# A change to a kernel

A Trainium2 kernel in raw Bass. Each change is traced through the code before it is run; then its result is given, and at the end why.

## The inputs

The reference program's inputs, by name, type and shape:

~~~text
x: float32 [4, 512, 512]
ctx_1024: float32 [4, 512, 256]
L0_attn_weight_qkv: float32 [768, 512]
L0_attn_weight_proj: float32 [512, 512]
L0_xattn_in_proj_w: float32 [512, 256]
L0_xattn_conv_w: float32 [512, 4]
L0_xattn_conv_b: float32 [512]
L0_xattn_x_proj_w: float32 [48, 512]
L0_xattn_dt_proj_w: float32 [512, 16]
L0_xattn_dt_proj_b: float32 [512]
L0_xattn_A_log: float32 [512, 16]
L0_xattn_D: float32 [512]
L0_ffn_lut: float32 [16]
L0_ffn_gate_idx: int32 [1376, 512]
L0_ffn_up_idx: int32 [1376, 512]
L0_ffn_down_idx: int32 [512, 1376]
~~~

## The kernel

This version passes the check below. Parts that the changes do not touch are left out, as marked.

~~~python
import concourse.bass as bass
from concourse import mybir
from contextlib import ExitStack
S, L, H = 4, 512, 512
QT, HD = 4, 32
DM, DI, DS, DR, TAPS = 256, 512, 16, 16, 4
P = 128
LQ = L // S
ET = DI // P
HT = H // P
CR = 4
DR_RING = 8
# ... lines 13 to 20 left out
def decoder_kernel(nc, xT, x, ctxT, wqkvT, wpT, ipT, chan, xpT, dtT, lut, idx, ident_c, headsum_c, spread_c,
# ... lines 22 to 32 left out
    with top:
# ... lines 34 to 43 left out
        layer(nc, top, ident, banks, (stats, meanvar, vareps, rstd, shift, minus_half), xT, x, ctxT, wqkvT, wpT,
              ipT, chan, xpT, dtT, ident_c, x1_scratch, y_scratch, y2_scratch, c_scratch, lut, idx, x2_scratch,
              wd_scratch, w0_scratch, out)
def layer(nc, top, ident, banks, ln, xT, x, ctxT, wqkvT, wpT, ipT, chan, xpT, dtT, ident_c, x1_scratch,
          y_scratch, y2_scratch, c_scratch, lut, idx, x2_scratch, wd_scratch, w0_scratch, out):
# ... lines 49 to 94 left out
    with ffn_buffers as ctx:
        def sb(name, shape, dt=f32):
            return ctx.enter_context(nc.sbuf_tensor(name, shape, dt))
        table = sb("table", [P, 16])
        table_gap = sb("table_gap", [P, 8])
# ... lines 100 to 120 left out
        (ip_in, ch_in, ident_in, wqkv_in, wp_in, w_in, ctx_in, xT_in, x_in, negA_ready, setup_done, mask_ready, half_ready,
# ... lines 122 to 126 left out
         rstd_ready, mean_rstd_ready, shift_ready, x1_ready, c_stored, x1_out, y_out, ysum_out) = [sem(n) for n in (
# ... lines 128 to 132 left out
             "rstd_ready mean_rstd_ready shift_ready x1_ready c_stored x1_out y_out ysum_out").split()]
# ... lines 134 to 137 left out
        G0 = DS * S - DS // 2
        N_W = 3
        OWN_FROM = 3
        WARM = 4
        DOWN = (3, 2, 1)
        N_ROW = len(DOWN)
        nth = lambda s: S - 1 - s
        PV = [(i, j) for i in DOWN for j in range(i + 1)]
        N_PV = len(PV)
        pv_done = lambda i: sum(k + 1 for k in DOWN if k >= i)
        DT_JOBS = lambda m: [(kind, m, e + d) for e in (0, 2) for kind in ("dt", "expneg") for d in (0, 1)]
        RAMP_JOBS = ([("in", 0, et) for et in range(ET)] + [("kv", 0, s) for s in range(S - 1)] + [("xp", 0, 0)] + DT_JOBS(0)
                     + [("bt", 0, 0), ("kv", 0, 3), ("q", 0, 3)] + [("uT", 0, lc) for lc in range(S)]
                     + [("dT", 0, lc) for lc in range(S)] + [("q", 0, 2), ("q", 0, 1)])
        NEXT_AT = {(0, 0): ("in", 0), (0, 1): ("in", 1), (0, 2): ("in", 2), (0, 3): ("in", 3),
                   (4, 2): ("kv", 0), (4, 3): ("kv", 1), (6, 0): ("kv", 2), (6, 1): ("kv", 3),
                   (7, 1): ("uT", 2), (7, 2): ("uT", 3), (8, 0): ("dt", 0), (8, 1): ("dt", 1),
                   (10, 0): ("dt", 2), (10, 1): ("dt", 3), (12, 0): ("q", 3), (12, 1): ("q", 2), (12, 2): ("q", 1),
                   (12, 3): ("dT", 0), (13, 0): ("dT", 1), (13, 1): ("dT", 2), (13, 2): ("dT", 3)}
        ALSO_AT = {(4, 1): ("xp", 0), (6, 1): ("bt", 0), (7, 0): ("uT", 0)}
# ... lines 158 to 167 stand in the diff
            if (n, et) in att_at:
                out.append(("att", b, att_at[n, et]))
            if b + 1 < S:
                for table in (ALSO_AT, NEXT_AT, THEN_AT):
                    if (n, et) in table:
                        kind, i = table[n, et]
                        out.append((kind, b + 1, i))
                        if kind == "dt" and i % 2:
                            out += [("expneg", b + 1, i - 1), ("expneg", b + 1, i)]
            proj_at = PROJ_AT if b + 1 < S else LAST_PROJ_AT
            if (n, et) in proj_at:
                out.append(("proj", b, proj_at[n, et]))
            return out
        ORDERED = RAMP_JOBS + [job for b in range(S) for n in range(DS) for et in range(ET) for job in jobs_of(b, n, et)]
        N_RAMP = len(RAMP_JOBS)
        BANK = [at % 8 if at < N_RAMP else NB + at % (8 - NB) for at in range(len(ORDERED))]
        bank_of = lambda job: BANK[ORDERED.index(job)]
        def group_sum(g):
            if g >= G0:
                return ysum_out, ET * (g - G0) + ET
# ... lines 188 to 205 left out
        def bank_freed(job):
            at = ORDERED.index(job)
            before = [ORDERED[i] for i in range(at) if BANK[i] == BANK[at]]
# ... lines 209 to 236 left out
        first_table, first_gap, first_wait = flat_decay[:, 0:16], flat_decay[:, 16:24], flat_decay[:, 24:40]
        first_bit = lambda k: first_words.bitcast(u8).rearrange("p (n four) -> p n four", four=4)[:, :, k]
        FIRST_MUX = [(0, 1, 1), (2, 3, 1), (0, 2, 2), (4, 5, 1), (6, 7, 1), (4, 6, 2), (0, 4, 3)]
        first_idx_in, first_lut_in, first_gap_step, first_bits_step, first_leaf_ready, first_mux_ready, first_stored, first_in = [
            sem(n) for n in ("first_idx_in first_lut_in first_gap_step first_bits_step first_leaf_ready "
# ... lines 242 to 248 left out
        (gate_ready, gated, yT_out, x1y_ready, stat2_ready, mv2_ready, ve2_ready, rstd2_ready,
         shift2_ready, x2_ready, x2T_out, x2hi_ready, x2lo_ready, lut_in, gap_ready, bits_ready,
         spread_ready, diff_ready, leaf_ready, leaf7_ready, mux_ready, whi_ready, wlo_ready, wd_stored, gate_up_out, silu_ready,
         h_ready, wdhi_ready, wdlo_ready, hghi_ready, hglo_ready, group_step, hhi_ready, hlo_ready, down_out, x2_in,
         res4_ready, stat4_ready, mv4_ready, ve4_ready, rstd4_ready, shift4_ready, out_ready, stored) = [
             sem(n) for n in (
                 "gate_ready gated yT_out x1y_ready stat2_ready mv2_ready ve2_ready rstd2_ready "
                 "shift2_ready x2_ready x2T_out x2hi_ready x2lo_ready lut_in gap_ready bits_ready "
                 "spread_ready diff_ready leaf_ready leaf7_ready mux_ready whi_ready wlo_ready wd_stored gate_up_out silu_ready "
# ... lines 258 to 305 left out
        with nc.Block() as block:
            @block.sync
            def _(sp):
# ... lines 309 to 320 left out
                def load_x(c):
# ... lines 322 to 324 left out
                    elif c:
# ... lines 326 to 330 left out
                def repeat_c(g):
# ... lines 332 to 338 left out
                    sp.dma_start(crep[:, g % CR, :], c_scratch[m, n:n + 1, :].to_broadcast([P, L]))\
# ... lines 340 to 348 left out
                    sp.wait_ge(hc_ready, UN * m + 2 * ET)
                    sp.dma_start(y2_rows[:, m], group(DS * m + 1)).then_inc(odd_first, 16)
                def load_idx(kind, f):
                    first = 0 if kind == "gate_up" else 2 * H
                    par = side(kind, f)
                    sp.dma_start(idx_sb[:, par, 0:wide(kind)], idx[f, :, first:first + wide(kind)])\
                        .then_inc(idx_in[par], 16)
                def chunk_done(kind, f):
                    sp.wait_ge(mux_ready, nth_chunk(kind, f) * 7 + 7)
                def store_x2(b):
                    sp.wait_ge(x2_ready, b * 4 + 4)
                    sp.dma_start(x2_scratch[b].rearrange("(t p) h -> p t h", p=P), x1b[b]).then_inc(x2_out[b], 16)
                def store_wd(f):
                    chunk_done("down", f)
                    sp.dma_start(wd_scratch[f], w_down[:]).then_inc(wd_stored, 16)
                def load_row(b):
                    sp.wait_ge(*group_sum(DS * b + DS - 2))
# ... lines 366 to 371 stand in the diff
                sp.dma_start(first_words, idx[0, :, 0:2 * H]).then_inc(first_idx_in, 16)
                sp.dma_start(wqkv[:], wqkvT.rearrange("(t p) n -> p t n", p=P)).then_inc(wqkv_in, 16)
                load_ctx(1)
                sp.dma_start(wp[:], wpT.rearrange("(t p) n -> p t n", p=P)).then_inc(wp_in, 16)
                load_x(0)
                store_c(0)
                for g in range(CR - 1):
                    repeat_c(g)
                store_skip(0)
                for b in range(S):
                    for n in range(DS):
                        g = DS * b + n + CR - 1
                        if n == 0 and b == 0:
                            load_xT(1)
                        if n == 3 and b:
                            store_x1(b - 1)
                        if n == 2 and b + 2 < S:
                            load_ctx(b + 2)
                        if n == 5 and 0 < b < S - 1:
                            load_x(b)
                        if n == 13 and b == S - 2:
                            load_x(b + 1)
                        if n == 6 and b + 1 < S:
                            store_c(b + 1)
                        if n == 13 and b + 2 < S:
                            load_xT(b + 2)
                        if n == 13 and b + 1 < S:
                            store_skip(b + 1)
                        if g < DS * S:
                            repeat_c(g)
                        if n == 0 and b == 0:
                            sp.wait_ge(first_mux_ready, 7)
                            sp.dma_start(w0_scratch, first_leaf(0)).then_inc(first_stored, 16)
                        if n == 2:
                            store_first_odd(b)
# ... lines 407 to 415 stand in the diff
                sp.wait_ge(decay_ready, UNITS)
# ... lines 417 to 422 stand in the diff
                load_idx("down", 0)
                store_x2(0)
                store_x2(1)
                store_x2(2)
                store_x2(3)
                chunk_done(*SECOND)
                load_idx("gate_up", 2)
                with sp.Fori(0, LAST - 2) as f:
                    chunk_done("down", f)
                    load_idx("down", f + 1)
                    store_wd(f)
                    chunk_done("gate_up", f + 2)
                    load_idx("gate_up", f + 3)
                chunk_done("down", LAST - 2)
                load_idx("down", LAST - 1)
                store_wd(LAST - 2)
                chunk_done("gate_up", LAST)
# ... lines 440 to 463 left out
            def _(pe):
# ... lines 465 to 534 left out
                def do_job(job):
# ... lines 536 to 543 left out
                    elif kind == "kv":
                        project_kv(m, i, bank)
                    elif kind == "q":
                        project_q(m, i, bank)
                    elif kind == "xp":
                        x_proj(m, bank)
                    elif kind == "bt":
                        b_transposed(m, bank)
                    elif kind == "dt":
                        delta_mm(m, i, bank)
                    elif kind == "uT":
                        u_transposed(m, i, bank)
                    elif kind == "dT":
                        delta_transposed(m, i, bank)
                    elif kind == "att":
# ... lines 559 to 570 left out
                def state_summed(g, et):
                    if g == G0 and et == 0:
# ... lines 573 to 578 left out
                    mm(banks[:, NB + et, :], ident[:], state[:, g % GR, et, :], start=g == G0, stop=False)\
                        .then_inc(ysum_out, 1)
                def rest_summed():
                    pe.wait_ge(y_in[S - 1], 16)
                    for et in range(ET):
                        mm(banks[:, NB + et, :], ident[:], y_last[:, et, :], start=False, stop=True)\
                            .then_inc(ysum_out, 1)
# ... lines 586 to 592 left out
                for k in range(UNITS):
# ... lines 594 to 596 left out
                    if k // ET - 3 >= G0:
# ... lines 598 to 601 left out
                def y_over(k):
# ... lines 603 to 605 left out
                    elif k == S:
# ... lines 607 to 615 left out
                def x2_over(k):
                    b, lts = HALVES[k]
                    pe.wait_ge(x2_ready, 2 * k + 2)
                    if k % S:
                        pe.wait_ge(x2lo_ready, 2 * k)
                    for ht in range(HT):
                        for i, lt in enumerate(lts):
                            at = ht % 2 * 2 + i
                            last = nc.tensor.transpose(banks[:, x2T_bank(k, ht // 2), at * P:(at + 1) * P],
                                                       x1b[b][:, lt, ht * P:(ht + 1) * P], ident[:])
                        if ht % 2:
                            last.then_inc(x2T_out, 1)
                def gate_up(f, par, blocks=range(TB), first=False, halves=range(2)):
                    pe.wait_ge(wlo_ready, f + 1)
                    for tb in blocks:
                        if first:
                            pe.wait_ge(x2lo_ready, 4 + 4 * tb)
                            pe.wait_ge(x1y_ready, 8 + tb // 2 * 8)
                        else:
                            pe.wait_ge(h_ready, f * 4 - 3 + tb)
                        for w in halves:
                            for t in range(HT):
                                for n, (ws, xs) in enumerate(((0, 0), (0, 1), (1, 0))):
                                    last = mm(banks[:, 2 * tb + w, :], wgu[par][:, w, ws, t * P:(t + 1) * P],
                                              x2T[:, tb, xs, t, :],
                                              start=t == 0 and n == 0, stop=t == HT - 1 and n == 2)
                        if 1 in halves:
                            last.then_inc(gate_up_out, 1)
                y_over(0)
                rest_summed()
                y_over(1)
# ... lines 647 to 655 stand in the diff
                    gate_up(f + 1, 0)
                def down(bank, f, hi, lo):
                    rows = P if f < FT - 1 else FLAST
                    for n, (h, w) in enumerate(((hi, wd[0]), (hi, wd[1]), (lo, wd[0]))):
                        last = mm(banks[:, bank, :], h[0:rows], w[0:rows, f, :],
                                  start=f == 0 and n == 0, stop=f == FT - 1 and n == 2)
                    return last
                pe.wait_ge(h_ready, FT * 4)
                for f in range(FT):
                    pe.wait_ge(wdlo_ready, f + 1)
                    pe.wait_ge(hglo_ready, f + 1)
                    for t in range(GT):
                        last = down(t, f, *[hg[f % 2][s][:, t * P:(t + 1) * P] for s in range(2)])
                        if f == FT - 1:
                            last.then_inc(down_out, 1)
                    if f < FT - 1:
                        last.then_inc(group_step, 1)
                def four_tiles(t0, first=False):
                    for d in range(4):
                        pe.wait_ge(hlo_ready, t0 + d - GT + 1)
                        if not first:
                            pe.wait_ge(res4_ready, t0 + d - 3)
                        for f in range(FT):
                            last = down(4 + d, f, h_hi[d % 2][:, f, :], h_lo[d % 2][:, f, :])
                        last.then_inc(down_out, 1)
                four_tiles(GT, first=True)
                with pe.Fori(2 * GT, TT - 3, 4) as t0:
                    four_tiles(t0)
            @block.scalar
            def _(act):
                A = nc.scalar.activation
                act.dma_start(ch[:], chan).then_inc(ch_in, 16)
                act.dma_start(ident[:], ident_c).then_inc(ident_in, 16)
                act.dma_start(xp_w[:], xpT.rearrange("(t p) n -> p t n", p=P)).then_inc(w_in, 16)
# ... lines 690 to 696 stand in the diff
                    if et == 0 and m:
                        act.wait_ge(u_ready, ET * m)
                        act.wait_ge(delta_ready, ET * m)
                    act.wait_ge(inproj_out, ET * m + et + 1)
                    A(conv_in[:, et, :], banks[:, bank_of(("in", m, et)), :], ACT.Identity, bias=conv_b(et),
                      scale=conv_w(et, TAPS - 1)).then_inc(xp_ready, 1)
                def silu_u(m):
                    if m:
                        act.wait_ge(y_init, 16 * m)
                    for et in range(ET):
                        act.wait_ge(tap_ready, (TAPS - 1) * (ET * m + et + 1))
                        A(u[:, et, :], conv_in[:, et, :], ACT.Silu).then_inc(u_ready, 1)
                    nc.scalar.preload_act_table_set("natural_log_exp_and_others")
                def keep_kv(c, s):
                    if s == 0 and c:
                        act.wait_ge(pv_step, N_PV * c)
                        act.wait_ge(att_out, S * (c - 1) + att_nth(0) + 1)
                    act.wait_ge(kv_out, S * c + s + 1)
# ... lines 715 to 784 left out
                def decays(g):
                    m, n = divmod(g, DS)
                    for et in range(ET):
                        k = ET * g + et
                        if n == 0:
                            act.wait_ge(delta_ready, ET * m + et + 1)
                        if k == 0:
                            act.wait_ge(first_mux_ready, 7)
                        if k >= DR_RING:
                            act.wait_ge(scan_ready, k - DR_RING + 1)
                        A(decay[:, k % DR_RING, :], delta[m % 2][:, et, :], ACT.Exp, scale=negA[:, et, n:n + 1])\
                            .then_inc(decay_ready, 1)
# ... lines 797 to 799 left out
                for s in range(S - 1):
                    keep_kv(0, s)
                keep_bc(0)
                softplus_parts(0, (0, 1))
                softplus_parts(0, (2, 3))
                keep_bt(0)
                keep_kv(0, 3)
                keep_uT(0)
                decays(0)
                scale_input(0)
                scale_input(1)
                decays(1)
                exp_scores(0)
                skip_term(0)
                for b in range(S):
                    more = b + 1 < S
                    m = c = b + 1
                    for n in range(DS):
# ... lines 818 to 835 stand in the diff
                                    keep_in(m, et)
                            elif n == 2:
                                silu_u(m)
                            elif n == 4:
                                keep_bc(m)
                                keep_kv(c, 0)
                                keep_kv(c, 1)
                            elif n == 5:
                                keep_kv(c, 2)
                                keep_kv(c, 3)
                                keep_bt(m)
                            elif n == 6:
                                keep_uT(m)
                            elif n == 7:
                                softplus_parts(m, (0, 1))
                            elif n == 9:
                                softplus_parts(m, (2, 3))
                            elif n == 10:
                                skip_term(m)
                            elif n == 13:
# ... lines 856 to 863 left out
                def norm_apply(k):
                    b, lts = HALVES[k]
                    act.wait_ge(shift2_ready, k + 1)
                    for i, lt in enumerate(lts):
                        A(x1b[b][:, lt, :], x1b[b][:, lt, :], ACT.Identity, bias=shift[:, lt:lt + 1],
                          scale=rstd[:, lt:lt + 1]).then_inc(x2_ready, 1)
                def x2T_hi(k):
# ... lines 871 to 873 left out
                    elif h == 0:
# ... lines 875 to 880 left out
                def leaves(kind, f, js=range(7)):
# ... lines 882 to 884 left out
                    for j in js:
                        if j == 0:
                            if not first and kind == "gate_up":
                                act.wait_ge(wlo_ready, f)
                            elif not first:
                                act.wait_ge(wd_stored, f * 16)
                        elif j in LEAF_AFTER:
                            act.wait_ge(mux_ready, q * 7 + LEAF_AFTER[j])
                        elif not (kind == "gate_up" and isinstance(f, int) and f == 1):
                            act.wait_ge(mux_ready, q * 7 - 7 + LEAF_AFTER_LAST[j])
                        A(buffer(LEAF_ROLE[j], kind, parity), bit_of(0, kind, parity), ACT.Identity,
                          bias=table[:, 2 * j:2 * j + 1], scale=table_gap[:, j:j + 1]).then_inc(leaf_ready, 1)
                def high_part(f, par):
                    if isinstance(f, int) and f == 0:
                        act.wait_ge(first_in, 16)
                    else:
                        act.wait_ge(mux_ready, nth_chunk("gate_up", f) * 7 + 7)
                    if not isinstance(f, int) or f >= 2:
                        act.wait_ge(gate_up_out, f * 4 - 4)
                    A(wgu[par][:, :, 0, :], w_gu[:], ACT.Copy).then_inc(whi_ready, 1)
                def silus(f, tb):
                    act.wait_ge(gate_up_out, f * 4 + tb + 1)
                    if not isinstance(f, int) or f or tb >= 2:
                        act.wait_ge(h_ready, f * 4 + tb - 1)
                    A(silu[:, tb % 2, :], banks[:, 2 * tb, :], ACT.Silu).then_inc(silu_ready, 1)
                early, late = range(4), range(4, 7)
                gates(0)
                gates(1)
                gates(2)
# ... lines 914 to 929 stand in the diff
                high_part(1, 1)
                def tile(f, par):
                    leaves("down", f)
                    if not isinstance(f, int):
                        silus(f, 0)
                    leaves("gate_up", f + 2, early)
                    if not isinstance(f, int):
                        silus(f, 1)
                    leaves("gate_up", f + 2, late)
                    silus(f, 2)
                    silus(f, 3)
                    high_part(f + 2, par)
                tile(0, 0)
                with act.Fori(1, LAST - 2, 2) as f:
                    tile(f, 1)
                    tile(f + 1, 0)
                for f in (LAST - 1, LAST):
# ... lines 947 to 967 left out
            def _(dve):
                V = nc.vector
                def earlier_taps(m, et):
                    dve.wait_ge(xp_ready, ET * m + et + 1)
                    for back in range(1, TAPS):
                        if back > 1:
                            dve.wait_ge(tap_ready, (TAPS - 1) * (ET * m + et) + back - 1)
                        V.scalar_tensor_tensor(conv_in[:, et, back:], banks[:, bank_of(("in", m, et)), 0:L - back],
                                               conv_w(et, TAPS - 1 - back), conv_in[:, et, back:], ALU.mult, ALU.add)\
                            .then_inc(tap_ready, 1)
                def head_products(c, i):
# ... lines 979 to 987 left out
                    V.tensor_tensor(buf[:, 0:i + 1, :].rearrange("p j (t d) -> p j t d", d=P),
                                    banks[:, bank_of(("q", c, i)), :].rearrange("p (t d) -> p t d", d=P).unsqueeze(1)
                                    .to_broadcast(shape),
                                    kv[:, 0:i + 1, 0:P].unsqueeze(2).to_broadcast(shape), ALU.mult)\
# ... lines 992 to 1009 left out
                def softplus(m, pair):
# ... lines 1011 to 1018 left out
                    for et in pair:
                        dve.wait_ge(rounded_ready, ET * m + et + 1)
                        V.tensor_tensor(t(et), t(et), full(et), ALU.subtract).then_inc(rest_ready, 1)
# ... lines 1022 to 1028 left out
                def du_product(m, lc):
                    dve.wait_ge(uT_ready, S * m + lc + 1)
                    dve.wait_ge(deltaT_out, S * m + lc + 1)
                    V.tensor_tensor(duT[m % 2][:, lc, :], banks[:, bank_of(("dT", m, lc)), :], duT[m % 2][:, lc, :],
                                    ALU.mult)\
# ... lines 1034 to 1046 left out
                def scan(k):
# ... lines 1048 to 1054 left out
                    if on_vector(g, et):
                        V.tensor_tensor_scan(banks[:, k % NB, :], decay[:, k % DR_RING, :], banks[:, k % NB, :], 0.0,
                                             ALU.mult, ALU.add).then_inc(scan_kept, 1)
                        dve.wait_ge(scan_kept, own_count(g))
                        dve.wait_ge(crep_in[g % CR], 16 * (g // CR) + 16)
                        V.tensor_tensor(state[:, g % GR, et, :], banks[:, k % NB, :], crep[:, g % CR, :], ALU.mult)\
                            .then_inc(scan_ready, 1)
                        return
                    V.tensor_tensor_scan(state[:, g % GR, et, :], decay[:, k % DR_RING, :], banks[:, k % NB, :], 0.0,
                                         ALU.mult, ALU.add).then_inc(scan_ready, 1)
                def spread_bits(kind, f):
# ... lines 1066 to 1068 left out
                    V.tensor_scalar(words, words, float(SPREAD), None, ALU.mult).then_inc(spread_ready, 1)
# ... lines 1070 to 1091 left out
                def gate_y(b):
# ... lines 1093 to 1098 left out
                    if b == S - 1:
                        for et in range(ET):
                            dve.wait_ge(ysum_out, ET * (DS * S - G0) + et + 1)
                            V.tensor_tensor(yb[b][:, et, :], banks[:, NB + et, :], gate[b][:, et, :], ALU.mult)\
                                .then_inc(gated, 1)
                    else:
                        V.tensor_tensor(yb[b], yb[b], gate[b], ALU.mult).then_inc(gated, 1)
# ... lines 1106 to 1124 left out
                def norm_shift(k):
                    cols = slice(HALVES[k][1][0], HALVES[k][1][-1] + 1)
                    dve.wait_ge(rstd2_ready, k + 1)
                    V.scalar_tensor_tensor(shift[:, cols], meanvar[:, cols, 0], -1.0, rstd[:, cols],
                                           ALU.mult, ALU.mult).then_inc(shift2_ready, 1)
                def x2T_lo(k):
# ... lines 1131 to 1133 left out
                    for j in range(2):
                        dve.wait_ge(x2hi_ready, 2 * k + j + 1)
                        V.tensor_tensor(x2T[:, b, 1, 2 * j:2 * j + 2, h * 2 * P:(h + 1) * 2 * P],
                                        banks[:, x2T_bank(k, j), :].rearrange("p (t n) -> p t n", t=2),
                                        x2T[:, b, 0, 2 * j:2 * j + 2, h * 2 * P:(h + 1) * 2 * P].bitcast(f32),
                                        ALU.subtract).then_inc(x2lo_ready, 1)
                def inner(f, tb):
                    dve.wait_ge(silu_ready, f * 4 + tb + 1)
                    V.tensor_tensor(hT[:, f, tb * 512:(tb + 1) * 512], silu[:, tb % 2, :],
                                    banks[:, 2 * tb + 1, :], ALU.mult).then_inc(h_ready, 1)
                def first_selects(steps):
                    for m in steps:
                        kept, other, bit = FIRST_MUX[m]
                        dve.wait_ge(first_leaf_ready, max(kept, other) + 1 if m < 6 and bit == 1 else 8)
                        if m in (2, 5, 6):
                            dve.wait_ge(first_mux_ready, m)
                        V.memset(first_wait[:, m:m + 1], 0.0)
                        V.copy_predicated(first_leaf(kept), first_bit(bit), first_leaf(other)).then_inc(first_mux_ready, 1)
                V.memset(score[:], MASKED).then_inc(mask_ready, 1)
# ... lines 1153 to 1180 stand in the diff
                head_sums(0, 3)
                head_products(0, 2)
                head_sums(0, 2)
                head_products(0, 1)
                head_sums(0, 1)
                row_maximum(0)
                TAPS_AT = {(1, 2): 0, (1, 3): 1, (2, 0): 2, (2, 1): 3}
                QK_AT = {(11, 2): 3, (11, 3): 2, (12, 1): 1}
# ... lines 1189 to 1195 stand in the diff
                    for n in range(DS):
                        for et in range(ET):
                            at = (n, et)
                            scan(UN * b + ET * n + et)
                            if b == 0 and at == (0, 1):
                                row_inverse(0)
                            if more:
                                if at in TAPS_AT:
                                    earlier_taps(m, TAPS_AT[at])
                                if at in QK_AT:
                                    head_products(c, QK_AT[at])
                                if at in SUMS_AT:
                                    head_sums(c, SUMS_AT[at])
                                if at in ((9, 0), (11, 0)):
                                    softplus(m, (0, 1) if n == 9 else (2, 3))
                                if at in DU_AT:
                                    du_product(m, DU_AT[at])
                                if at == (12, 3):
                                    row_maximum(c)
                                if at == (14, 2):
                                    row_inverse(c)
# ... lines 1217 to 1227 stand in the diff
                norm_stats(1)
                norm_shift(0)
                norm_stats(2)
                norm_shift(1)
# ... lines 1232 to 1237 stand in the diff
                spread_bits(*SECOND)
                norm_stats(4)
                single_bits(*SECOND)
                norm_shift(3)
                x2T_lo(2)
                for k in range(5, 2 * S):
                    norm_stats(k)
                    norm_shift(k - 1)
                    x2T_lo(k - 2)
                    select(*SECOND, (k - 5,), then=("down", 0))
                norm_shift(7)
                x2T_lo(6)
                select(*SECOND, (3,), then=("down", 0))
                x2T_lo(7)
                select(*SECOND, (4,))
                inner(0, 0)
                select(*SECOND, (5,))
                inner(0, 1)
# ... lines 1256 to 1275 left out
                for f in range(FT):
                    dve.wait_ge(wdhi_ready, f + 1)
                    V.tensor_tensor(wd[1][:, f, :], w_ring[f % 3], wd[0][:, f, :].bitcast(f32), ALU.subtract)\
                        .then_inc(wdlo_ready, 1)
                    dve.wait_ge(hghi_ready, f + 1)
                    V.tensor_tensor(hg[f % 2][1], hT[:, f, 0:GT * P], hg[f % 2][0].bitcast(f32), ALU.subtract)\
                        .then_inc(hglo_ready, 1)
                for what, t in ORDER:
                    if what == "split":
                        dve.wait_ge(hhi_ready, t - GT + 1)
                        V.tensor_tensor(h_lo[t % 2], hT[:, :, t * P:(t + 1) * P], h_hi[t % 2].bitcast(f32),
                                        ALU.subtract).then_inc(hlo_ready, 1)
# ... lines 1288 to 1301 left out
                    V.scalar_tensor_tensor(shift[:, j:j + 1], meanvar[:, j, 0:1], -1.0, rstd[:, j:j + 1],
                                           ALU.mult, ALU.mult).then_inc(shift4_ready, 1)
            @block.gpsimd
            def _(pool):
                G = nc.gpsimd
                def softmax_difference(c):
# ... lines 1308 to 1310 left out
                    G.tensor_tensor(prob[:], score[:], rowmax[:].unsqueeze(2).to_broadcast([P, S, S, NH]),
                                    ALU.subtract).then_inc(sub_ready, 1)
                def softmax_quotient(c):
                    pool.wait_ge(inv_ready, c + 1)
                    G.tensor_tensor(prob[:], prob[:], rowinv[:].unsqueeze(2).to_broadcast([P, S, S, NH]), ALU.mult)\
                        .then_inc(prob_ready, 1)
                def weighted_values(c, at):
                    i, j = PV[at]
                    buf = prod_a if i in (3, 1) else prod_b
                    if at == 0:
# ... lines 1321 to 1324 left out
                    G.tensor_tensor(buf[:, j, :].rearrange("p (t g d) -> p t g d", t=QT, d=HD),
                                    prob[:, i, j, :].rearrange("p (t g) -> p t g", g=4).unsqueeze(3)
                                    .to_broadcast(shape),
                                    kv[:, j, P:2 * P].rearrange("p (g d) -> p g d", d=HD).unsqueeze(1)
                                    .to_broadcast(shape), ALU.mult).then_inc(pv_step, 1)
                def output_product(k):
# ... lines 1331 to 1336 left out
                    G.tensor_tensor(state[:, g % GR, et, :], state[:, g % GR, et, :], crep[:, g % CR, :], ALU.mult)\
# ... lines 1338 to 1348 left out
                def add_odd_sum(b):
                    last = min(DS * b + DS, G0)
                    pool.wait_ge(*group_sum(last - 2))
                    pool.wait_ge(*group_sum(last - 1))
                    pool.dma_start(y_rows[:, b], y2_rows[:, b], accum_op=ALU.add, max_dma_last_dim=4 * ET * L)\
                        .then_inc(y_out, 16)
                def add_odd_to_row(b):
                    pool.wait_ge(y_in[b], 16)
                    pool.wait_ge(*group_sum(DS * b + DS - 1))
                    pool.dma_start(taken[b][:, 0:ROW], y2_rows[:, b], accum_op=ALU.add).then_inc(odd_in[b], 16)
                def norm_factors(c):
                    pool.wait_ge(mv_ready, S * c + S)
                    G.tensor_scalar(vareps[:], meanvar[:, :, 1], EPS, None, ALU.add).then_inc(ve_ready, 1)
                    pool.wait_ge(ve_ready, c + 1)
                    if c:
                        pool.wait_ge(x1_ready, S * c)
                    G.tensor_tensor(rstd[:], vareps[:], minus_half[:], ALU.pow).then_inc(rstd_ready, 1)
                    pool.wait_ge(rstd_ready, c + 1)
                    G.tensor_tensor(shift[:], meanvar[:, :, 0], rstd[:], ALU.mult).then_inc(mean_rstd_ready, 1)
                    pool.wait_ge(mean_rstd_ready, c + 1)
                    G.tensor_scalar(shift[:], shift[:], -1.0, None, ALU.mult).then_inc(shift_ready, 1)
# ... lines 1370 to 1382 stand in the diff
                    c = b + 1
                    for n in range(DS):
                        for et in range(ET):
                            at = (n, et)
                            k = UN * b + ET * n + et
                            output_product(k)
                            if et == 1 and ET <= k < ET * G0 + ET:
                                add_group(k // ET - 1)
                            if k == 2:
                                softmax_quotient(0)
                            w = k - 3 if b == 0 else k - UN * b
                            if 0 <= w < 7:
                                weighted_values(b, w)
                            if at in ((2, 3), (3, 0)):
                                weighted_values(b, 7 + n - 2)
                            if more:
                                if at == (12, 3):
                                    softmax_difference(c)
                                elif at == (14, 2):
                                    softmax_quotient(c)
                            if not more and at == (11, 3):
# ... lines 1404 to 1411 stand in the diff
                    pool.wait_ge(ve2_ready, k + 1)
                    pool.wait_ge(*((x2_ready, 2 * k - 2) if k >= 2 else (x1_ready, S * S)))
                    G.tensor_tensor(rstd[:, cols], vareps[:, cols], minus_half[:, cols], ALU.pow)\
                        .then_inc(rstd2_ready, 1)
                def last_leaf(kind, f):
                    q, parity = nth_chunk(kind, f), side(kind, f)
                    pool.wait_ge(bits_ready, q + 1)
                    if not (kind == "gate_up" and isinstance(f, int) and f == 1):
                        pool.wait_ge(mux_ready, q * 7)
                    G.tensor_tensor(pool_wait_here[:, 1:2], minus_half[:, 0:1], minus_half[:, 0:1], ALU.add)
                    G.tensor_scalar(buffer(4, kind, parity), bit_of(0, kind, parity), table_gap[:, 7:8],
                                    table[:, 14:15], ALU.mult, ALU.add).then_inc(leaf7_ready, 1)
                def low_part(f, par):
                    pool.wait_ge(whi_ready, f + 1)
                    G.tensor_tensor(wgu[par][:, :, 1, :], w_gu[:], wgu[par][:, :, 0, :].bitcast(f32),
                                    ALU.subtract).then_inc(wlo_ready, 1)
                for k in range(4):
# ... lines 1429 to 1432 left out
                pool.wait_ge(gap_ready, 1)
# ... lines 1434 to 1446 left out
                for what, t in ORDER:
                    if what == "norm":
# ... lines 1449 to 1452 left out
                        G.tensor_tensor(rstd[:, j:j + 1], vareps[:, j:j + 1], minus_half[:, j:j + 1], ALU.pow)\
                            .then_inc(rstd4_ready, 1)
def kernel(**inputs):
# ... lines 1456 to 1482 left out
    arrays = {
# ... lines 1484 to 1492 left out
        "lut": arr("L0_ffn_lut").reshape(1, 16),
# ... lines 1494 to 1508 left out
~~~

## The check

Each version is built for the chip and then run in the instruction-level simulator with its race detector on. The run must end, and the outputs must be finite and agree with the reference within bounds. A version can fail by a data race, a semaphore race, a deadlock, NaN or inf, wrong values, a read of memory that it has not written, or a refusal by the build. The simulator fills memory that was never written with NaN and refuses most reads of bytes that still belong to an earlier tile. The race detector takes semaphore waits and drains, with what follows from them, as order. Queue order serves between TensorE's matmuls and transposes, except in the row-tile case below; on another engine it does not order a compute instruction's write after an earlier compute instruction's read, whatever the distance. It also counts as data races, when nothing orders them, two engines on one PSUM bank and 32-partition quadrant, reads included; two matmuls from different row tiles of one tiling mode into one bank and quadrant; and two Pool instructions in which different Q7 cores both read or both write the same 16 partitions, the cores being counted from each operand's start partition. A wait on an engine's compute instruction covers its earlier compute instructions. Most reads of SBUF or PSUM bytes last written under another tensor's name are refused, padding included.

## Change 1, to the kernel above

~~~diff
--- before.py
+++ after.py
@@ -158,10 +158,10 @@
         THEN_AT = {(7, 0): ("uT", 1)}
         ATT_ORDER = (3, 0, 2, 1)
         ATT_AT = {(3, 0): 3, (3, 1): 0, (4, 1): 2, (6, 0): 1}
-        LAST_ATT_AT = {(3, 3): 3, (4, 0): 0, (4, 2): 2, (6, 1): 1}
+        LAST_ATT_AT = {(3, 0): 3, (3, 1): 0, (4, 0): 2, (5, 0): 1}
         att_nth = ATT_ORDER.index
         PROJ_AT = {(14, 1): 3, (14, 2): 2, (14, 3): 1, (15, 0): 0}
-        LAST_PROJ_AT = {(5, 1): 3, (5, 3): 2, (7, 0): 1, (7, 2): 0}
+        LAST_PROJ_AT = {(5, 1): 3, (5, 3): 2, (6, 1): 1, (6, 3): 0}
         def jobs_of(b, n, et):
             out = []
             att_at = ATT_AT if b + 1 < S else LAST_ATT_AT
@@ -366,6 +366,7 @@
                     sp.dma_start(x1b[b][:, 0:3, :], x1_scratch[b].rearrange("(t p) h -> p t h", p=P)[:, 0:3, :])\
                         .then_inc(x1_in[b], 16)
                     sp.dma_start(yb[b], y_scratch[b].rearrange("(p t) l -> p t l", p=P)).then_inc(y_in[b], 16)
+                sp.dma_start(first_table, lut.to_broadcast([P, 16])).then_inc(first_lut_in, 16)
                 sp.dma_start(ip[:], ipT.rearrange("(t p) n -> p t n", p=P)).then_inc(ip_in, 16)
                 load_ctx(0)
                 load_xT(0)
@@ -407,9 +408,9 @@
                         if b == S - 1 and n == 8:
                             sp.wait_ge(shift_ready, S)
                             sp.wait_ge(x1_out, 16 * (S - 1))
-                        if b == S - 1 and 8 <= n < 8 + S - 1:
+                        if b == S - 1 and 8 <= n < 8 + S - 2:
                             load_row(n - 8)
-                        if b == S - 1 and n == 13:
+                        if b == S - 1 and n == 11:
                             sp.dma_start(table[:], lut.to_broadcast([P, 16])).then_inc(lut_in, 16)
                             sp.wait_ge(y_out, 16)
                             sp.dma_start(y_last, y_scratch[b].rearrange("(p t) l -> p t l", p=P)).then_inc(y_in[b], 16)
@@ -417,6 +418,7 @@
                 sp.wait_ge(scaled_ready, S * DS * S)
                 sp.dma_start(x1b[S - 1][:, 0:3, :], x1_scratch[S - 1].rearrange("(t p) h -> p t h", p=P)[:, 0:3, :])\
                     .then_inc(x1_in[S - 1], 16)
+                load_row(2)
                 sp.wait_ge(first_stored, 16)
                 sp.dma_start(w_gu[:].rearrange("p w n -> p (w n)"), w0_scratch).then_inc(first_in, 16)
                 load_idx(*SECOND)
@@ -647,9 +649,9 @@
                 for k in range(2 * S):
                     if k + 2 < 2 * S:
                         y_over(k + 2)
+                    x2_over(k)
                     if 3 <= k < 7:
                         gate_up(0, 0, ((k - 3) // 2,), first=True, halves=((k - 3) % 2,))
-                    x2_over(k)
                 gate_up(0, 0, (2, 3), first=True)
                 with pe.Fori(1, FT - 1, 2) as f:
                     gate_up(f, 1)
@@ -690,7 +692,6 @@
                 act.dma_start(dt_w[2 * DS:3 * DS, :], dtT).then_inc(w_in, 16)
                 act.dma_start(dt_w[3 * DS:3 * DS + 1, :].rearrange("o (t p) -> o t p", t=ET),
                               chan[:, :, TAPS + 1:TAPS + 2].rearrange("p t o -> o t p"), allow_slow_non_contiguous=True)                    .then_inc(w_in, 16)
-                act.dma_start(first_table, lut.to_broadcast([P, 16])).then_inc(first_lut_in, 16)
                 act.wait_ge(ch_in, 16)
                 A(negA[:], a_log, ACT.Exp).then_inc(negA_ready, 1)
                 def keep_in(m, et):
@@ -818,18 +819,21 @@
                         g = DS * b + n + 2
                         if g < DS * S:
                             scale_input(g)
+                        if g < DS * S and more:
                             decays(g)
                         if n == 0 and b:
                             normalized(b - 1)
-                        if n == (2 if more else 3):
+                        if n == 2:
                             keep_attT(b, 3)
                             keep_attT(b, 0)
-                        elif n == 4:
+                        elif n == (4 if more else 3):
                             keep_attT(b, 2)
-                        elif n == (5 if more else 6):
+                        elif n == (5 if more else 4):
                             keep_attT(b, 1)
-                        if n == 9 and not more:
+                        if n == 8 and not more:
                             normalized(b)
+                        if g < DS * S and not more:
+                            decays(g)
                         if more:
                             if n == 0:
                                 for et in range(ET):
@@ -914,16 +918,16 @@
                 gates(3)
                 high_part(0, 0)
                 norm_apply(0)
-                norm_apply(1)
-                act.wait_ge(gap_ready, 1)
-                act.wait_ge(ysum_out, ET * (DS * S - G0) + ET)
-                WITH_HALF = {2: (0,), 3: (1, 2), 4: (3,)}
+                WITH_HALF = {2: (0,), 3: (1,), 4: (2,), 5: (3,)}
                 for k in range(2 * S):
                     x2T_hi(k)
+                    if k == 2:
+                        act.wait_ge(gap_ready, 1)
+                        act.wait_ge(ysum_out, ET * (DS * S - G0) + ET)
                     if k in WITH_HALF:
                         leaves(*SECOND, WITH_HALF[k])
-                    if k + 2 < 2 * S:
-                        norm_apply(k + 2)
+                    if k + 1 < 2 * S:
+                        norm_apply(k + 1)
                 leaves(*SECOND, (4, 5, 6))
                 silus(0, 0)
                 silus(0, 1)
@@ -1153,28 +1157,23 @@
                 dve.wait_ge(mask_ready, 1)
                 V.memset(score[:, 0, 0, :], 0.0).then_inc(setup_done, 1)
                 V.memset(bc_dt[2 * DS:4 * DS, :], 1.0).then_inc(setup_done, 1)
-                dve.wait_ge(first_lut_in, 16)
-                first_pairs = first_table.rearrange("p (j two) -> p j two", two=2)
-                V.tensor_tensor(first_gap, first_pairs[:, :, 1], first_pairs[:, :, 0], ALU.subtract).then_inc(first_gap_step, 1)
-                dve.wait_ge(first_gap_step, 1)
-                V.tensor_scalar(first_gap, first_gap, 0.5, None, ALU.mult).then_inc(first_gap_step, 1)
                 dve.wait_ge(ch_in, 16)
                 for et in range(ET):
                     earlier_taps(0, et)
-                    if et == 1:
+                    if et == 0:
                         dve.wait_ge(first_idx_in, 16)
                         V.tensor_scalar(first_words, first_words, float(SPREAD), None, ALU.mult).then_inc(first_bits_step, 1)
-                    elif et == 2:
+                    elif et == 1:
                         dve.wait_ge(first_bits_step, 1)
                         V.tensor_scalar(first_words, first_words, BYTE_BITS, None, ALU.bitwise_and)\
                             .then_inc(first_bits_step, 1)
                 dve.wait_ge(negA_ready, 1)
                 V.tensor_scalar(negA[:], negA[:], -1.0, None, ALU.mult).then_inc(setup_done, 1)
                 dve.wait_ge(setup_done, 3)
-                first_selects(range(5))
+                first_selects(range(6))
                 softplus(0, (0, 1))
                 softplus(0, (2, 3))
-                first_selects((5, 6))
+                first_selects((6,))
                 head_products(0, 3)
                 for lc in range(S):
                     du_product(0, lc)
@@ -1189,7 +1188,7 @@
                 SUMS_AT = {(11, 3): 3, (12, 0): 2, (12, 2): 1}
                 DU_AT = {(12, 3): 0, (13, 0): 1, (13, 1): 2, (13, 2): 3}
                 RES_AT = {(14, 1): 3, (14, 2): 2, (15, 0): 1, (15, 1): 0}
-                LAST_RES_AT = {(5, 2): 3, (6, 0): 2, (7, 1): 1, (7, 3): 0}
+                LAST_RES_AT = {(5, 2): 3, (6, 0): 2, (6, 2): 1, (7, 0): 0}
                 for b in range(S):
                     more = b + 1 < S
                     m = c = b + 1
@@ -1217,11 +1216,12 @@
                             res_at = RES_AT if more else LAST_RES_AT
                             if at in res_at:
                                 residual(b, res_at[at])
-                dve.wait_ge(lut_in, 16)
-                pairs = table[:].rearrange("p (j two) -> p j two", two=2)
-                V.tensor_tensor(table_gap[:], pairs[:, :, 1], pairs[:, :, 0], ALU.subtract).then_inc(diff_ready, 1)
-                dve.wait_ge(diff_ready, 1)
-                V.tensor_scalar(table_gap[:], table_gap[:], 0.5, None, ALU.mult).then_inc(gap_ready, 1)
+                def second_gap():
+                    dve.wait_ge(lut_in, 16)
+                    pairs = table[:].rearrange("p (j two) -> p j two", two=2)
+                    V.tensor_tensor(table_gap[:], pairs[:, :, 1], pairs[:, :, 0], ALU.subtract).then_inc(diff_ready, 1)
+                    dve.wait_ge(diff_ready, 1)
+                    V.tensor_scalar(table_gap[:], table_gap[:], 0.5, None, ALU.mult).then_inc(gap_ready, 1)
                 gate_y(0)
                 gate_y(1)
                 norm_stats(0)
@@ -1232,6 +1232,7 @@
                 x2T_lo(0)
                 gate_y(3)
                 norm_stats(3)
+                second_gap()
                 gate_y(2)
                 norm_shift(2)
                 x2T_lo(1)
@@ -1370,13 +1371,18 @@
                 G.memset(state[:, 0, 0, :], 0.0).then_inc(zeros_ready, 1)
                 G.memset(minus_half[:], -0.5).then_inc(half_ready, 1)
                 pool.wait_ge(half_ready, 1)
+                pool.wait_ge(first_lut_in, 16)
+                first_pairs = first_table.rearrange("p (j two) -> p j two", two=2)
+                G.tensor_tensor(first_gap, first_pairs[:, :, 1], first_pairs[:, :, 0], ALU.subtract).then_inc(first_gap_step, 1)
+                pool.wait_ge(first_gap_step, 1)
+                G.tensor_scalar(first_gap, first_gap, 0.5, None, ALU.mult).then_inc(first_gap_step, 1)
                 pool.wait_ge(first_gap_step, 2)
                 pool.wait_ge(first_bits_step, 2)
                 for j in range(8):
                     G.tensor_tensor(first_wait[:, 8 + j:9 + j], minus_half[:, 0:1], minus_half[:, 0:1], ALU.add)
                     G.tensor_scalar(first_leaf(j), first_bit(0), first_gap[:, j:j + 1], first_table[:, 2 * j:2 * j + 1],
                                     ALU.mult, ALU.add).then_inc(first_leaf_ready, 1)
-                ODD_AT = {(13, 0): 0, (13, 3): 1, (14, 2): 2}
+                ODD_AT = {(13, 0): 0, (13, 3): 1}
                 softmax_difference(0)
                 for b in range(S):
                     more = b + 1 < S
@@ -1404,8 +1410,9 @@
                                 add_odd_sum(b)
                             if not more and at in ODD_AT:
                                 add_odd_to_row(ODD_AT[at])
-                            if at == ((15, 2) if more else (8, 1)):
+                            if at == ((15, 2) if more else (7, 1)):
                                 norm_factors(b)
+                add_odd_to_row(2)
                 def stage2_rstd(k):
                     b, lts = HALVES[k]
                     cols = slice(lts[0], lts[-1] + 1)
~~~

### Trace

1. The diff, in order.
 - `LAST_ATT_AT`, `LAST_PROJ_AT`: last-batch attention and projection jobs move earlier; job order, hence `BANK`, changes.
 - SP: issues the `first_table` load (`first_lut_in`); ACT loses it.
 - SP: `load_row(2)` moves behind the `x1b[S - 1]` load; the `table` and `y_last` loads move from n=13 to n=11.
 - PE: `x2_over(k)` now precedes `gate_up(0, 0, ...)`.
 - ACT, last batch: `decays(g)` goes after the `keep_attT` and `normalized` calls, which move earlier.
 - ACT tail: `norm_apply` runs one ahead instead of two; the `gap_ready` and `ysum_out` waits move to k=2; leaves spread over k=2..5.
 - DVE: `first_gap` arithmetic leaves; bit steps one tap earlier; six first selects before softplus; `LAST_RES_AT` earlier; `second_gap()` after `norm_stats(3)`.
 - Pool: computes `first_gap`; `add_odd_to_row(2)` after the loop; last `norm_factors` at (7, 1).

2. Banks of the last jobs. `state_summed` writes `banks[:, NB + et, :]` for four et, so NB=4 fits eight banks and late jobs rotate over four. The old last-batch order was att 3,0,2, proj 3,2, att 1, proj 1,0. The new one is att 3,0,2,1, proj 3,2,1,0. The total stays eight, and `bank_freed` derives the previous occupant from `ORDERED`. The four atts take the banks of batch 2's proj 3,2,1,0, consumed at (14,1) to (15,1). The four projs take the banks of att 3,0,2,1, emptied by `keep_attT` at n=2, 2, 3, 4. Every occupant is emptied well before its successor at (5,1) to (6,3).

3. Does ACT block PE by delaying decays? At n=2 it has issued `scale_input` through local group 4 and decays through 3, then waits for att at (3,0) and (3,1). PE there is at local k=12, 13 and needs banks released by scans 8 and 9, groups 2 only. At n=3 the job is at (4,0), k=16, needing scan 12 in group 3; decays reach 4. At n=4 the job is at (5,0), k=20, needing scan 16 in group 4; decays reach 5. All are available.
 Inputs: `PV` has 4, 3 and 2 products for rows 3, 2, 1. Pool has issued seven by (1,2) and the last two at (2,3), (3,0). att 2 at (4,0) and att 1 at (5,0) therefore come after them. If Pool waits at (2,3) for att 3 to release `prod_a`, att 3 at (3,0) needs no later Pool product, so that ends too.

4. Projection, residual, normalization. proj at (5,1), (5,3), (6,1), (6,3) meets residual at (5,2), (6,0), (6,2), (7,0), one unit or more later. `norm_factors(3)` at Pool (7,1) waits `mv_ready` 16, which follows DVE's (7,0) residual. DVE there needs nothing from Pool beyond that unit. ACT's `normalized` at n=8 waits for those factors with decays through group 9 already out. SP's `shift_ready` wait at n=8 comes after `repeat_c` for local groups through 10. No cycle forms.

5. First table. SP issues `first_table` first and increments by 16. Pool waits `first_lut_in` 16, subtracts, waits `first_gap_step` 1, scales, waits 2: semaphore waits separate each dependent pair. Operands are SBUF, legal for GpSimd, and every instruction covers the same partitions, so the Trainium skill's "GPSIMD Engine Reference" warning about one core reading another core's partitions does not bite. `first_pairs` is defined inside Pool's function; the DVE copy has no remaining printed user. `decays` overwrites this region only after `first_mux_ready` 7, which follows `first_leaf_ready` and so Pool's reads.
 The bit steps keep `first_bits_step` 1 then 2. Select m=5 waits leaves 8 and mux 5; m=6 waits mux 6. Pool's leaves depend on no softplus step, so moving m=5 forward cannot block.

6. SP rows. `load_row(0)`, `(1)` issue at n=8, 9. At n=11 SP waits `y_out` 16, given once by Pool at (11,3). `repeat_c` for local group 14 precedes that wait in the same iteration, so Pool can reach (11,3); only group 15 is behind. `load_row(2)` then waits a long-past group sum. Pool's post-loop `add_odd_to_row(2)` waits `y_in[2]`, which SP reaches after `decay_ready` and `scaled_ready`, neither needing Pool past its loop. `gate_y(2)` comes after. What `y_last` overlays is left out.

7. The removed early ACT waits. Could `x2T_hi(0)` overwrite bytes that PE or DVE still reads? `x2T_out` comes from `x2_over(0)`, queued behind `rest_summed()` on PE, and the Trainium skill's "TensorE: Matmul & The Clock Gate" says matmuls complete in program order. That covers `ysum_out`. `x2_over(0)` also waits `x2_ready` 2, after `shift2_ready` 1, after all DVE scans, and through `rstd2_ready` after Pool's loop. The leaves, which read `table_gap`, still follow `gap_ready`.

8. Tail order by hand.
 - k=0: `norm_shift(0)`, `norm_apply(0)`, `y_over(2)`, `x2_over(0)`, `x2T_hi(0)`, `norm_apply(1)`. DVE's `norm_shift(1)` precedes `x2T_lo(0)`.
 - k=1: `x2_over(1)` needs `x2_ready` 4 and `x2lo_ready` 2, both given. `norm_apply(2)` needs `norm_shift(2)`, before `x2T_lo(1)`; Pool's rstd(2) needs `x2_ready` 2.
 - k=2: ACT waits `gap_ready`; `second_gap` has only `lut_in` to wait for. Leaf 0 may wait for the bits; DVE reaches `single_bits` after `norm_stats(4)`, fed by PE's `y_over(4)`, ahead of `x2_over(2)`. The `k == S` arm of `y_over` is left out.
 - k=3: `norm_shift(3)` needs rstd(3), which needs `x2_ready` 4. Then `norm_apply(3)`, `x2T_hi(3)`, leaf 1. Select 0 sits behind `x2T_lo(3)`.
 - k=5: leaf 3 follows `x2T_hi(5)`, needing `x2T_lo(4)` and `norm_apply(5)`. DVE does `norm_shift(5)` and `x2T_lo(4)` before select 1, so a select 1 taking leaf 3 (the `FIRST_MUX` order) still ends.
 - k=7: leaves 4..6 follow `x2T_hi(7)`, which needs `x2T_lo(6)` and `norm_shift(7)`, both before select 3.

9. PE swap. `x2_over(3)` now lacks the preceding `x1y_ready` 8 and `x2lo_ready` 4 waits. Its own waits are `x2_ready` 8, after batch 1's statistics, and `x2lo_ready` 6. `x2_over(4)` has no x2lo wait but still follows k=3's gate_up. gate_up keeps its waits on banks 0 to 3: `x2lo_ready` 8 for tb=1 covers the evacuation of halves 0 to 3. No new bank overlap appears.

10. Weighing. Nothing printed gives a race, cycle or illegal operand. The riskiest new access is `x2T_hi(0)` without its earlier waits, closed by `act`'s dependence on `x2T_out` behind `rest_summed()`. Remaining doubt lies in the overlay of `y_last` and the hidden select order. The forecast is a pass.

Verdict before the run: it passes the check (chance of passing: 77 in 100).

### Result

The version passed the check.

## Why change 1 passed

A near version deadlocked:

~~~text
DeadlockException: Deadlock detected!
simulate(): machine quiescent with 7 timeline(s) still parked — deadlock:
  Core 0: ACT waits for DVE, DVE waits for ACT.
  The program has branches, so an instruction said to be still to come may never run.
  Core 0: ACT is stuck at I-4849 (EventSemaphore, just before kernel.py:882): gap_ready (Sem220) is 0 and must be >= 1. DVE I-6804 (TensorScalarPtr, kernel.py:1223) would add 1, but comes 17 instructions after I-6772, where DVE is stuck.
[cut]
~~~

From that version to this one:

~~~diff
--- before.py
+++ after.py
@@ -919,9 +919,10 @@
                 high_part(0, 0)
                 norm_apply(0)
-                act.wait_ge(gap_ready, 1)
-                act.wait_ge(ysum_out, ET * (DS * S - G0) + ET)
                 WITH_HALF = {2: (0,), 3: (1,), 4: (2,), 5: (3,)}
                 for k in range(2 * S):
                     x2T_hi(k)
+                    if k == 2:
+                        act.wait_ge(gap_ready, 1)
+                        act.wait_ge(ysum_out, ET * (DS * S - G0) + ET)
                     if k in WITH_HALF:
                         leaves(*SECOND, WITH_HALF[k])
~~~

The likeliest place to break was ACT's `gap_ready` wait, because `second_gap()` now follows `x2T_lo(0)`, `gate_y(3)` and `norm_stats(3)` on DVE.

In the near version ACT waited for `gap_ready` before the loop, so before `x2T_hi(0)`. DVE's `x2T_lo(0)` waits `x2hi_ready` 1. The left-out `x2T_hi` body presumably gives that increment. The message fits: ACT is stuck with `gap_ready` at 0, and DVE, 17 instructions short of the instruction that adds 1, waits for ACT. The cut text does not name DVE's wait, so `x2T_lo(0)` is the likely one.

Here `if k == 2:` puts the wait after `x2T_hi(0)`, `x2T_hi(1)`, `x2T_hi(2)`, `norm_apply(1)` and `norm_apply(2)`. `norm_apply(2)` needs `shift2_ready` 3 from `norm_shift(2)`, which follows `second_gap()` on DVE, so the gap is already issued when ACT reaches its wait. The first leaf, at k=2, still follows the wait.

In the kernel before the change the gap arithmetic stood ahead of `gate_y(0)`, so an early ACT wait was safe there. The rule comes from the code and the message: a wait must not precede, on its own queue, work that the waited-for instruction's queue needs first.

The trace in hindsight. Step 8 decided it by running `x2T_hi(0)` and `norm_apply(1)` before the k=2 wait. It did not name the cycle avoided: step 7 asked about the removed waits as overwrites, and step 10 ranked that highest.

Step 8, "`second_gap` has only `lut_in` to wait for", is false: it also waits `diff_ready` 1, and it queues behind `x2T_lo(0)`, `gate_y(3)` and `norm_stats(3)`.

Step 4, "`repeat_c` for local groups through 10", is false: at n=8, 8 + CR - 1 is 11, and that call precedes the wait.

Left-out lines carry part of steps 2, 3, 6 and 8: `bank_freed`, the product waits, `y_last`'s overlay, the `y_over` arm and the selects. The pass settles these doubts for the simulator; the chip is not run.

To carry over. When a producer moves later in one engine's queue, list what that queue must finish before it, and check that the waiting engine issues its share of that work ahead of its wait.
